# A change to a kernel

A Trainium2 kernel in raw Bass. Each change is traced through the code before it is run; then its result is given, and at the end why.

## The kernel

This version passes the check below. Parts that the changes do not touch are left out, as marked.

~~~python
import numpy as np
import concourse.bass as bass
from concourse import mybir
from contextlib import ExitStack
F32 = mybir.dt.float32
F32R = mybir.dt.float32r
BF16 = mybir.dt.bfloat16
F16 = mybir.dt.float16
ALU = mybir.AluOpType
ACT = mybir.ActivationFunctionType
AX = mybir.AxisListType
ds = bass.ds
P = 128
BATCH, SEQ, DM = 2, 2048, 128
TOK = BATCH * SEQ
HEADS, KV, HD, LAT = 8, 2, 128, 32
REP = HEADS // KV
HID = 512
FFN_W, FFN_COLS = {}, 0
for _name, _in, _out in (("w1", DM, HID), ("w2", DM, HID), ("h1", HID, HID), ("h2", HID, HID), ("w3", HID, DM)):
    FFN_W[_name] = (FFN_COLS, _in // 128, _out)
    FFN_COLS += _in // 128 * _out
EPS = 1e-5
GT = 512
TPG = GT // P
GROUPS = TOK // GT
QG = SEQ // GT
KT = SEQ // P
VW = LAT + 1
VPARTS = 3
VC = VPARTS * VW
SROWS = 3 * LAT
SCALE = float(HD) ** -0.5
NEG = -1e30
PSHIFT = 14.0 * float(np.log(2.0))
STORES = 2 * KV + 3
class Chain:
    def __init__(self, eng, sem, base=0):
        self.eng, self.sem, self.base, self.n = eng, sem, base, 0
# ... lines 40 to 43 left out
def layer(nc, x, wqT, wkd, wvd, wkuT, wvuT, wo, ffn_w, s1, s2, sh1, sh2, s3, out):
    q_dram = nc.dram_tensor("q_parts", [2, HEADS * LAT, TOK], F32, kind="Internal").ap()
    k_dram = nc.dram_tensor("k_parts", [2, KV * LAT, TOK], F32, kind="Internal").ap()
    v_dram = nc.dram_tensor("v_parts", [P, KV, TOK // P, VC], BF16, kind="Internal").ap()
    with ExitStack() as keep:
        sb = lambda name, shape, dt: keep.enter_context(nc.sbuf_tensor(name, shape, dt))
        W = {}
        W["ident"] = sb("ident", [P, P], F32)
# ... lines 52 to 61 left out
        W["s1"], W["s2"], W["sh1"], W["sh2"] = (sb("scale_" + n, [P, 4], F32) for n in ("w1", "w2", "h1", "h2"))
        W["s3"] = sb("scale_w3", [P, 1], F32)
        W["y"] = sb("y_lat", [P, BATCH * KT, HEADS * LAT], F32)
        prepare(nc, W, x, wqT, wkd, wvd, wkuT, wvuT, wo, ffn_w, s1, s2, sh1, sh2, s3,
                q_dram, k_dram, v_dram)
        attend(nc, W, ffn_w, q_dram, k_dram, v_dram)
        finish(nc, W, out)
def prepare(nc, W, x, wqT, wkd, wvd, wkuT, wvuT, wo, ffn_w, s1, s2, sh1, sh2, s3,
            q_dram, k_dram, v_dram):
    with ExitStack() as ctx:
        sb = lambda name, shape, dt: ctx.enter_context(nc.sbuf_tensor(name, shape, dt))
        sem = lambda name: ctx.enter_context(nc.semaphore(name))
        psum = lambda name, shape: ctx.enter_context(nc.psum_tensor(name, shape, F32))
# ... lines 75 to 84 left out
        rstd = [sb(f"rstd{u}", [P, TPG], F32) for u in range(2)]
        xn = [sb(f"xn{u}", [P, TPG, DM], F32) for u in range(2)]
        xnT = [sb(f"xnT{u}", [P, GT], F32) for u in range(2)]
        qh = [sb(f"qh{u}", [P, KV, GT], F32R) for u in range(2)]
        ql = [sb(f"ql{u}", [P, KV, GT], F32R) for u in range(2)]
        kh = [sb(f"kh{u}", [KV * LAT, GT], F32R) for u in range(2)]
        kl = [sb(f"kl{u}", [KV * LAT, GT], F32R) for u in range(2)]
        vp = [sb(f"vp{u}", [P, KV, TPG, VC], BF16) for u in range(2)]
        vf = [sb(f"vf{u}", [P, KV, TPG, LAT], F32) for u in range(2)]
        zeros = sb("zeros", [P, KV, TPG, LAT], F32)
        held = sb("held", [P, 1], F32)
        psT = psum("psT", [P, GT])
        psK = psum("psK", [P, GT])
        psQ = [psum(f"psQ{c}", [P, GT]) for c in range(KV)]
        psV = psum("psV", [P, TPG, KV * LAT])
        psA = psum("psA", [P, KV, P])
        psW = psum("psW", [P, KV, P])
        w_loaded = sem("w_loaded")
        ffn_loaded = sem("ffn_loaded")
        consts = sem("consts")
        x_loaded = sem("x_loaded")
        mv_ready = sem("mv_ready")
        rstd_ready = sem("rstd_ready")
        xn_ready = sem("xn_ready")
        t_ready = sem("t_ready")
        xnT_ready = sem("xnT_ready")
# ... lines 111 to 114 left out
        lo_ready = sem("lo_ready")
        v_ready = sem("v_ready")
        vf_ready = sem("vf_ready")
        stored = [sem(f"stored{u}") for u in range(2)]
        d1 = sem("dve_chain")
        p1 = sem("pool_chain")
        v_chain = sem("v_chain")
        X_LOADS = 4
        XT = TOK // P // X_LOADS
        def load_x(sp, n):
            tiles = slice(n * XT, (n + 1) * XT)
            sp.dma_start(W["x"][:, tiles, :], x[n * XT * P:(n + 1) * XT * P, :].rearrange("(t p) d -> p t d", p=P))\
              .then_inc(x_loaded, 16)
        with nc.Block() as block:
            @block.sync
            def _(sp):
                load_x(sp, 0)
                sp.dma_start(wq_sb[:, :, :], wqT.rearrange("(h d) m -> d h m", d=HD)).then_inc(w_loaded, 16)
                sp.dma_start(wku[:, :], wkuT).then_inc(w_loaded, 16)
                sp.dma_start(wkd_sb[:, :], wkd).then_inc(w_loaded, 16)
                sp.dma_start(wvd_sb[:, :], wvd).then_inc(w_loaded, 16)
                sp.dma_start(wo_sb[:, :, :], wo.rearrange("(h d) m -> d h m", d=HD)).then_inc(w_loaded, 16)
                sp.wait_ge(consts, 1)
                for r in range(REP):
                    sp.dma_start(wvu_pad[:, r, r, :], wvuT).then_inc(w_loaded, 16)
                for n in range(1, X_LOADS):
                    load_x(sp, n)
                for n, s in (("s1", s1), ("s2", s2), ("sh1", sh1), ("sh2", sh2), ("s3", s3)):
                    sp.dma_start(W[n][:, :], s).then_inc(ffn_loaded, 16)
                with sp.Fori(0, GROUPS // 2) as i:
                    for u in range(2):
                        tok = ds(sp.snap((2 * i + u) * GT), GT)
                        tiles = ds(sp.snap((2 * i + u) * TPG), TPG)
                        sp.wait_ge(lo_ready, 3 * (2 * i + u + 2))
                        for c in range(KV):
                            sp.dma_start(q_dram[1, c * P:(c + 1) * P, tok], ql[u][:, c, :].bitcast(F32))\
                              .then_inc(stored[u], 16)
                            sp.dma_start(q_dram[0, c * P:(c + 1) * P, tok], qh[u][:, c, :].bitcast(F32))\
                              .then_inc(stored[u], 16)
                        sp.dma_start(k_dram[0, :, tok], kh[u][:, :].bitcast(F32)).then_inc(stored[u], 16)
                        sp.dma_start(k_dram[1, :, tok], kl[u][:, :].bitcast(F32)).then_inc(stored[u], 16)
                        sp.wait_ge(v_ready, 2 * i + u + 1)
                        sp.dma_start(v_dram[:, :, tiles, :], vp[u][:, :, :, :]).then_inc(stored[u], 16)
                for u in range(2):
                    sp.wait_ge(stored[u], STORES * 16 * (GROUPS // 2 + 1))
                sp.wait_ge(ffn_loaded, 16 * 5)
            @block.gpsimd
            def _(pool):
                pool.memset(wvu_pad[:, :, :, :], 0.0).then_inc(consts, 1)
                pool.memset(W["mhalf"][:, :], -0.5)
                pool.memset(W["eps"][:, :], EPS)
                pool.memset(W["ones"][:, :], 1.0)
                pool.memset(W["w_cut"][:, :], 0.0)
                pool.memset(zeros[:, :, :, :], 0.0)
                pool.memset(W["ident"][:, :], 0.0).then_inc(p1, 1)
                pool.wait_ge(p1, 1)
                pool.affine_select(out=W["ident"][:, :], in_=W["ident"][:, :], compare_op=ALU.not_equal, fill=1.0,
                                   base=0, pattern=[[-1, P]], channel_multiplier=1).then_inc(p1, 1)
                pool.wait_ge(p1, 2)
                pool.tensor_copy(W["identb"][:, :], W["ident"][:, :]).then_inc(consts, 1)
                def rstd_of(j, u):
                    pool.wait_ge(mv_ready, j + 1)
                    pool.tensor_tensor(ve[u][:, :], mv[u][:, :, 1], W["eps"][:, :], ALU.add).then_inc(p1, 1)
                    pool.wait_ge(p1, 2 + j + 1)
                    pool.tensor_tensor(rstd[u][:, :], ve[u][:, :], W["mhalf"][:, :], ALU.pow).then_inc(rstd_ready, 1)
                rstd_of(0, 0)
                with pool.Fori(0, GROUPS // 2) as i:
                    for u in range(2):
                        j = 2 * i + u
                        rstd_of(j + 1, 1 - u)
                        pool.wait_ge(vf_ready, 1 + j + 1)
                        v = vf[u][:, :, :, :]
                        part = [vp[u][:, :, :, VW * n:VW * n + LAT] for n in range(VPARTS)]
                        link = Chain(pool, v_chain, 4 * j)
                        link(pool.tensor_tensor(part[0], v, zeros[:, :, :, :], ALU.add))
                        link(pool.tensor_tensor(v, v, part[0], ALU.subtract))
                        link(pool.tensor_tensor(part[1], v, zeros[:, :, :, :], ALU.add))
                        link(pool.tensor_tensor(v, v, part[1], ALU.subtract))
                        pool.tensor_tensor(part[2], v, zeros[:, :, :, :], ALU.add).then_inc(v_ready, 1)
            @block.scalar
            def _(act):
                act.sem_inc(vf_ready, 1)
                act.wait_ge(qw_ready, 1)
                act.activation(q_w[:, :, :], psA[:, :, :], ACT.Copy).then_inc(w_ready, 1)
                act.wait_ge(qw_ready, 2)
                act.activation(W["wo_eff"][:, :, :], psW[:, :, :], ACT.Copy).then_inc(w_ready, 1)
                with act.Fori(0, GROUPS // 2) as i:
                    for u in range(2):
                        j = 2 * i + u
                        act.wait_ge(t_ready, j + 1)
                        act.activation(xnT[u][:, :], psT[:, :], ACT.Copy).then_inc(xnT_ready, 1)
                        act.wait_ge(stored[u], STORES * 16 * (i + 1))
                        act.wait_ge(proj_ready, 4 * j + 1)
                        act.activation(kh[u][:, :], psK[0:KV * LAT, :], ACT.Copy).then_inc(hi_ready, 1)
                        for c in range(KV):
                            act.wait_ge(proj_ready, 4 * j + 2 + c)
                            act.activation(qh[u][:, c, :], psQ[c][:, :], ACT.Copy).then_inc(hi_ready, 1)
                        act.wait_ge(proj_ready, 4 * j + 4)
                        act.activation(vf[u][:, :, :, :], psV[:, :, :].rearrange("p t (c l) -> p c t l", c=KV),
                                       ACT.Copy).then_inc(vf_ready, 1)
            @block.vector
            def _(dve):
                for u in range(2):
                    dve.memset(vp[u][:, :, :, :], 0.0).then_inc(d1, 1)
                dve.wait_ge(d1, 2)
                for u in range(2):
                    dve.memset(vp[u][:, :, :, LAT:LAT + 1], 1.0).then_inc(d1, 1)
                dve.wait_ge(d1, 4)
                for u in range(2):
                    dve.sem_inc(stored[u], STORES * 16)
                dve.sem_inc(lo_ready, 3)
                def x_tile(j, t):
                    return W["x"][:, ds(j % GROUPS * TPG + t, 1), :].rearrange("p o d -> p (o d)")
                def moments(j, i, u):
                    for t in range(TPG):
                        last = dve.bn_stats(bst[u][:, t, :], x_tile(j, t))
                    last.then_inc(d1, 1)
                    dve.wait_ge(d1, 4 + j + 1)
                    dve.memset(held[:, :], 0.0)
                    for t in range(TPG):
                        last = dve.bn_aggr(mv[u][:, t, :], bst[u][:, t, :])
                    last.then_inc(mv_ready, 1)
                def normalise(j, u):
                    dve.wait_ge(mv_ready, j + 1)
                    dve.wait_ge(rstd_ready, j + 1)
                    for t in range(TPG):
                        last = dve.tensor_scalar(xn[u][:, t, :], x_tile(j, t), mv[u][:, t, 0:1],
                                                 rstd[u][:, t:t + 1], ALU.subtract, ALU.mult)
                    last.then_inc(xn_ready, 1)
                dve.wait_ge(x_loaded, 16 * X_LOADS)
                moments(0, 0, 0)
                normalise(0, 0)
                with dve.Fori(0, GROUPS // 2) as i:
                    for u in range(2):
                        j = 2 * i + u
                        moments(j + 1, i + u, 1 - u)
                        dve.wait_ge(hi_ready, 3 * j + 1)
                        dve.tensor_tensor(kl[u][:, :], psK[0:KV * LAT, :], kh[u][:, :].bitcast(F32), ALU.subtract)\
                           .then_inc(lo_ready, 1)
                        normalise(j + 1, 1 - u)
                        for c in range(KV):
                            dve.wait_ge(hi_ready, 3 * j + 2 + c)
                            dve.tensor_tensor(ql[u][:, c, :], psQ[c][:, :], qh[u][:, c, :].bitcast(F32),
                                              ALU.subtract).then_inc(lo_ready, 1)
            @block.tensor
            def _(pe):
                pe.wait_ge(w_loaded, 16 * 9)
                for h in range(HEADS):
                    c, r = divmod(h, REP)
                    last = pe.matmul(psA[:, c, r * LAT:(r + 1) * LAT], wq_sb[:, h, :], wku[:, :],
                                     start=True, stop=True)
                last.then_inc(qw_ready, 1)
                for c in range(KV):
                    for r in range(REP):
                        last = pe.matmul(psW[:, c, :], wvu_pad[:, r, :, :].rearrange("p a l -> p (a l)"),
                                         wo_sb[:, c * REP + r, :], start=(r == 0), stop=(r == REP - 1))
                last.then_inc(qw_ready, 1)
                pe.wait_ge(consts, 2)
                pe.wait_ge(w_ready, 1)
                with pe.Fori(0, GROUPS // 2) as i:
                    for u in range(2):
                        j = 2 * i + u
                        pe.wait_ge(xn_ready, j + 1)
                        for t in range(TPG):
                            last = pe.transpose(psT[:, t * P:(t + 1) * P], xn[u][:, t, :], W["ident"][:, :])
                        last.then_inc(t_ready, 1)
                        pe.wait_ge(xnT_ready, j + 1)
                        pe.wait_ge(lo_ready, 3 * j + 1)
                        pe.matmul(psK[0:KV * LAT, :], wkd_sb[:, :], xnT[u][:, :], start=True, stop=True)\
                          .then_inc(proj_ready, 1)
                        for c in range(KV):
                            pe.wait_ge(lo_ready, 3 * j + 2 + c)
                            pe.matmul(psQ[c][:, :], q_w[:, c, :], xnT[u][:, :], start=True, stop=True)\
                              .then_inc(proj_ready, 1)
                        pe.wait_ge(vf_ready, j + 1)
                        for t in range(TPG):
                            last = pe.matmul(psV[:, t, :], xnT[u][:, t * P:(t + 1) * P], wvd_sb[:, :],
                                             start=True, stop=True)
                        last.then_inc(proj_ready, 1)
LAG = 3
NP_BUF = 5
JOBS = BATCH * QG
LEAD = 28
TURN = 2
POOL_SHARE = 0.88
# ... lines 300 to 302 left out
        self.tiles, at = [], 0
# ... lines 304 to 309 left out
        self.last = first + 2 == TPG * (self.g + 1)
PAIRS = [Pair(job, first) for job in range(JOBS) for first in range(0, TPG * (job % QG + 1), 2)]
STEPS = len(PAIRS)
TAIL = STEPS
CHUNKS = [(job, t, c, GT if c < job % QG else (t + 1) * P)
          for job in range(JOBS) for t in range(TPG) for c in range(job % QG + 1)]
NCH = len(CHUNKS)
SHARE = [[LEAD + n for n in range(NCH) if min(n // 2, STEPS) == p or (p == TAIL and n // 2 == STEPS - 1)]
# ... lines 318 to 321 left out
TURNS = [[(n // NCH, CHUNKS[n % NCH][0]) for p in range(STEPS + 1) for n in SHARE[p]
          if ends_job(n) and min(p + TURN, TAIL) == step] for step in range(STEPS + 1)]
PRE_TURNS = [CHUNKS[n][0] for n in range(LEAD) if ends_job(n)]
# ... lines 325 to 327 left out
def rest_columns(k):
    width = PAIRS[k % STEPS].width
    cut = int(width * POOL_SHARE) // 64 * 64
    return slice(0, cut), slice(cut, width)
def ended(p):
    return PAIRS[p].job if 0 <= p < STEPS and PAIRS[p].last else None
def ended_before(p):
    return sum(1 for m in range(p) if ended(m) is not None)
def attend(nc, W, ffn_w, q_dram, k_dram, v_dram):
    with ExitStack() as ctx:
        sb = lambda name, shape, dt: ctx.enter_context(nc.sbuf_tensor(name, shape, dt))
        sem = lambda name: ctx.enter_context(nc.semaphore("a_" + name))
        psum = lambda name, shape: ctx.enter_context(nc.psum_tensor(name, shape, F32))
        qs = [sb(f"qs{e}", [P, SEQ], F32R) for e in range(BATCH)]
        ks = [sb(f"ks{e}", [P, SEQ], F32R) for e in range(BATCH)]
        vs = [sb(f"vs{e}", [P, KT, VC], BF16) for e in range(BATCH)]
        prob = [sb(f"prob{n}", [P, 2 * GT], F32) for n in range(NP_BUF)]
        rest = [sb(f"rest{n}", [P, 2 * GT], F16) for n in range(NP_BUF)]
        acc_sb = [sb(f"acc_sb{n}", [VC, GT], F32) for n in range(2)]
        mask_q = sb("mask_q", [P, P], BF16)
        mask_k = sb("mask_k", [P, P], BF16)
        shift = sb("shift", [P, 1], F32)
        mpart = [sb(f"mpart{n}", [P, TPG, QG], F32) for n in range(2)]
        nmax = sb("nmax", [P, TPG], F32)
        mcols = sb("mcols", [P, TPG, P], BF16)
        sums = sb("sums", [P, TPG, VW], F32)
        rden = sb("rden", [P, TPG], F32)
        s_max = [psum(f"s_max{n}", [P, GT]) for n in range(2)]
        s_t = [psum(f"s_t{n}", [P, 2 * GT]) for n in range(2)]
        acc = psum("acc", [P, GT])
        misc = psum("misc", [P, TPG, P])
        turned_max = misc[:, :, :].rearrange("p t q -> p (t q)").bitcast(BF16)[:, 0:GT]
        qk_loaded = [sem(f"qk_loaded{e}") for e in range(BATCH)]
        v_loaded = [sem(f"v_loaded{e}") for e in range(BATCH)]
        consts = sem("consts")
        pool_chain = sem("pool_chain")
        dve_start = sem("dve_start")
        w_loaded = sem("w_loaded")
        w_hi_ready, w_lo_ready, cut_noted = sem("w_hi_ready"), sem("w_lo_ready"), sem("cut_noted")
        smax_ready = sem("smax_ready")
# ... lines 368 to 382 left out
        FREE_MAX, FREE_ST, FREE_P, FREE_ACC, FREE_Y = 2, 2, NP_BUF, 1, 1
# ... lines 384 to 389 left out
        def heads(body):
            def run(eng):
                with eng.Fori(0, HEADS - 1) as h:
                    body(h, False)
                body(HEADS - 1, True)
            return run
        def take_rest(eng, k, number, columns, done):
            n = k % NP_BUF
            eng.wait_ge(exp_done, FREE_ST + number + 1)
            eng.tensor_tensor(rest[n][:, columns], prob[n][:, columns],
                              prob[n][:, :].bitcast(BF16)[:, 1::2][:, columns], ALU.subtract).then_inc(done, 1)
        with nc.Block() as block:
            @block.sync
            def _(sp):
                def load_qk(h, e):
                    tok = slice(e * SEQ, (e + 1) * SEQ)
                    for n, part in enumerate((0, 0, 1)):
                        sp.dma_start(qs[e][n * LAT:(n + 1) * LAT, :].bitcast(F32),
                                     q_dram[part, ds(h * LAT, LAT), tok]).then_inc(qk_loaded[e], 16)
                    for n, part in enumerate((0, 1, 0)):
                        sp.dma_start(ks[e][n * LAT:(n + 1) * LAT, :].bitcast(F32),
                                     k_dram[part, ds(h // REP * LAT, LAT), tok]).then_inc(qk_loaded[e], 16)
                def load_v(h, e):
                    sp.dma_start(vs[e][:, :, :], v_dram[:, ds(h // REP, 1), e * KT:(e + 1) * KT, :]
                                 .rearrange("p o t c -> p (o t) c")).then_inc(v_loaded[e], 16)
                def load_w(h):
                    sp.dma_start(W["w_raw"][:, :], ffn_w[:, ds(h * (FFN_COLS // HEADS), FFN_COLS // HEADS)])\
                      .then_inc(w_loaded, 16)
                for e in range(BATCH):
                    load_qk(0, e)
                for e in range(BATCH):
                    load_v(0, e)
                load_w(0)
                with sp.Fori(0, HEADS - 1) as h:
                    sp.wait_ge(w_lo_ready, h + 1)
                    load_w(h + 1)
                    for e in range(BATCH):
                        sp.wait_ge(st_ready, h * STEPS + STEPS // BATCH * (e + 1))
                        load_qk(h + 1, e)
                        sp.wait_ge(pv_done, FREE_P + h * STEPS + STEPS // BATCH * (e + 1))
                        load_v(h + 1, e)
            @block.gpsimd
            def _(pool):
                link = Chain(pool, pool_chain)
                link(pool.memset(mask_q[:, :], 0.0))
                link(pool.affine_select(out=mask_q[:, :], in_=mask_q[:, :], compare_op=ALU.is_ge, fill=NEG,
                                        base=0, pattern=[[-1, P]], channel_multiplier=1))
                link(pool.memset(mask_k[:, :], 0.0))
                link(pool.affine_select(out=mask_k[:, :], in_=mask_k[:, :], compare_op=ALU.is_ge, fill=NEG,
                                        base=0, pattern=[[1, P]], channel_multiplier=-1))
                pool.sem_inc(consts, 1)
                for k in range(LAG):
                    take_rest(pool, k, k, rest_columns(k)[0], rest_pool)
                def body(h, last):
                    for p in range(STEPS):
                        k = pair_at(p + LAG, last)
                        if k is not None:
                            take_rest(pool, k, h * STEPS + k, rest_columns(k)[0], rest_pool)
                        if p == 2:
                            pool.wait_ge(w_hi_ready, h + 1)
                            part = ds(h * (FFN_COLS // HEADS), FFN_COLS // HEADS)
                            pool.tensor_tensor(W["w_lo"][:, part], W["w_raw"][:, :],
                                               W["w_hi"][:, part].bitcast(F32), ALU.subtract)\
                                .then_inc(w_lo_ready, 1)
                heads(body)(pool)
            @block.scalar
            def _(act):
                act.sem_inc(exp_done, FREE_ST)
                act.sem_inc(acc_copied, FREE_ACC)
                def mrow(job, number):
                    e, g = divmod(job, QG)
                    act.wait_ge(turn_ready, number + 1)
                    act.activation(qs[e][SROWS:P, g * GT:(g + 1) * GT], turned_max[SROWS:P, :], ACT.Copy)\
                       .then_inc(mrow_ready, 1)
                def exponentials(k, number):
                    width = PAIRS[k % STEPS].width
                    act.wait_ge(st_ready, number + 1)
                    act.wait_ge(pv_done, number + 1)
                    act.activation(prob[k % NP_BUF][:, 0:width], s_t[k % 2][:, 0:width], ACT.Exp,
                                   bias=shift[:, 0:1], scale=SCALE).then_inc(exp_done, 1)
                def body(h, last):
                    for p in range(STEPS + 1):
                        if p < STEPS and (k := pair_at(p + LAG, last)) is not None:
                            exponentials(k, h * STEPS + k)
                        for job, number in turns(p, h, last):
                            mrow(job, number)
                        if (job := ended(p)) is not None:
                            act.wait_ge(pv_done, FREE_P + h * STEPS + p + 1)
                            act.activation(acc_sb[job % 2][:, :], acc[0:VC, :], ACT.Copy).then_inc(acc_copied, 1)
                        if p == 0:
                            part = ds(h * (FFN_COLS // HEADS), FFN_COLS // HEADS)
                            act.wait_ge(w_loaded, 16 * (h + 1))
                            act.activation(W["w_hi"][:, part], W["w_raw"][:, :], ACT.Copy)\
                               .then_inc(w_hi_ready, 1)
                act.wait_ge(consts, 2)
                for job in PRE_TURNS:
                    mrow(job, job)
                for k in range(LAG):
                    exponentials(k, k)
                heads(body)(act)
            @block.vector
            def _(dve):
                for e in range(BATCH):
                    dve.memset(ks[e][SROWS:P, :].bitcast(F32), 0.0).then_inc(dve_start, 1)
                dve.memset(mcols[:, :, :], 0.0)
                dve.memset(shift[:, :], PSHIFT).then_inc(dve_start, 1)
                dve.wait_ge(dve_start, 3)
                for e in range(BATCH):
                    dve.memset(ks[e][SROWS:SROWS + 2, :].bitcast(F32), 1.0).then_inc(dve_start, 1)
                dve.wait_ge(dve_start, 5)
                dve.sem_inc(consts, 1)
                dve.sem_inc(max_done, FREE_MAX)
                dve.sem_inc(y_read, FREE_Y)
                def maximum(n, h):
# ... lines 504 to 553 left out
            def _(pe):
# ... lines 555 to 631 left out
                            turned = turned + 1
                        if p < STEPS:
                            multiply(p, h)
                pe.wait_ge(consts, 2)
                for n in range(LEAD + TURN):
                    if n < LEAD:
                        scores_q(n, 0)
# ... lines 639 to 643 left out
def finish(nc, W, out):
    with ExitStack() as ctx:
        sb = lambda name, shape, dt: ctx.enter_context(nc.sbuf_tensor(name, shape, dt))
        sem = lambda name: ctx.enter_context(nc.semaphore("f_" + name))
        psum = lambda name, shape: ctx.enter_context(nc.psum_tensor(name, shape, F32))
        MT = HID // P
# ... lines 650 to 657 left out
        xn = sb("f_xn", [P, TPG, DM], F32)
# ... lines 659 to 665 left out
        on = sb("f_on", [P, TPG, DM], F32)
# ... lines 667 to 683 left out
        nrm_ready, x1_ready, xn_ready = sem("nrm_ready"), sem("x1_ready"), sem("xn_ready")
# ... lines 685 to 690 left out
        stored = [sem(f"stored{u}") for u in two]
        cut_found, cut_counted, cut_known = sem("cut_found"), sem("cut_counted"), sem("cut_known")
        HIGHS, LOWS_DVE, LOWS_POOL = 3 * MT, MT // 2 + 2 * MT, MT // 2
# ... lines 694 to 706 left out
            def _(sp):
                def load_y(j, u):
                    sp.dma_start(ys[u][:, :, :], W["y"][:, ds(j % GROUPS * TPG, TPG), :]).then_inc(y_loaded[u], 16)
                for j in range(4):
                    if j >= 2:
                        sp.wait_ge(y_turned, KV * (j - 1))
                    load_y(j, j % 2)
                def body(i, j, u):
                    sp.wait_ge(y_turned, KV * (j + 3))
                    load_y(j + 4, u)
                    sp.wait_ge(res_ready, 1 + j + 1)
                    sp.dma_start(out[ds(j * GT, GT), :].rearrange("(t p) d -> p t d", p=P), res[1 - u][:, :, :])\
                      .then_inc(stored[1 - u], 16)
                groups(sp, body)
                for u in two:
                    sp.wait_ge(y_loaded[u], 16 * (2 + GROUPS // 2))
                sp.wait_ge(stored[0], 16 * (2 + GROUPS // 2))
                sp.wait_ge(stored[1], 16 * (1 + GROUPS // 2))
# ... lines 725 to 728 left out
                def rstd_of(n, count):
                    pool.wait_ge(mv_ready[n], count)
                    pool.tensor_tensor(ve[n][:, :], mv[n][:, :, 1], W["eps"][:, :], ALU.add).then_inc(pc[n], 1)
                    pool.wait_ge(pc[n], count)
                    pool.tensor_tensor(rstd[n][:, :], ve[n][:, :], W["mhalf"][:, :], ALU.pow).then_inc(rs[n], 1)
# ... lines 734 to 754 left out
                def body(i, j, u):
                    low(j, 0)
                    low(j, 1)
                    rstd_of("a", 1 + j + 1)
                    add_attention(j + 1)
                    rstd_of("o", j + 1)
                    rstd_of("b", 1 + j + 1)
                    add_ffn(j, i, u)
# ... lines 763 to 816 left out
                def moments(n, count, src):
                    for t in range(TPG):
                        last = dve.bn_stats(stats[n][:, t, :], src(t))
                    last.then_inc(st[n], 1)
                    dve.wait_ge(st[n], count)
                    dve.memset(held[n][:, :], 0.0)
                    for t in range(TPG):
                        last = dve.bn_aggr(mv[n][:, t, :], stats[n][:, t, :])
                    last.then_inc(mv_ready[n], 1)
                def normalise(n, count, dst, src, done):
                    dve.wait_ge(mv_ready[n], count)
                    dve.wait_ge(rs[n], count)
                    for t in range(TPG):
                        last = dve.tensor_scalar(dst[:, t, :], src(t), mv[n][:, t, 0:1],
                                                 rstd[n][:, t:t + 1], ALU.subtract, ALU.mult)
                    last.then_inc(done, 1)
# ... lines 833 to 988 left out
def kernel(L0_attn_x, L0_attn_wq, L0_attn_wk_down, L0_attn_wv_down, L0_attn_wk_up, L0_attn_wv_up, L0_attn_wo,
# ... lines 990 to 995 left out
    tiles = lambda w: np.asarray(w).T.reshape(-1, P, np.asarray(w).shape[0]).transpose(1, 0, 2).reshape(P, -1)
# ... lines 997 to 999 left out
        "wo": f(L0_attn_wo), "ffn_w": np.concatenate([tiles(w) for w in (L0_ffn_w1_w, L0_ffn_w2_w, L0_ffn_h1_w,
                                                                  L0_ffn_h2_w, L0_ffn_w3_w)], axis=1), "s1": column(L0_ffn_w1_s), "s2": column(L0_ffn_w2_s),
# ... lines 1002 to 1004 left out
    aps = {n: nc.dram_tensor("in_" + n, a.shape, F32, kind="ExternalInput").ap() for n, a in ins.items()}
    out = nc.dram_tensor("out_0", (TOK, DM), F32, kind="ExternalOutput").ap()
# ... lines 1007 to 1010 left out
~~~

## The check

Each version is built for the chip and then run in the instruction-level simulator with its race detector on. The run must end, and the outputs must be finite and agree with the reference within bounds. A version can fail by a data race, a semaphore race, a deadlock, NaN or inf, wrong values, a read of memory that it has not written, or a refusal by the build. The simulator fills memory that was never written with NaN and refuses most reads of bytes that still belong to an earlier tile.

## Change 1, to the kernel above

~~~diff
--- before.py
+++ after.py
@@ -62,11 +62,39 @@
         W["s1"], W["s2"], W["sh1"], W["sh2"] = (sb("scale_" + n, [P, 4], F32) for n in ("w1", "w2", "h1", "h2"))
         W["s3"] = sb("scale_w3", [P, 1], F32)
         W["y"] = sb("y_lat", [P, BATCH * KT, HEADS * LAT], F32)
-        prepare(nc, W, x, wqT, wkd, wvd, wkuT, wvuT, wo, ffn_w, s1, s2, sh1, sh2, s3,
-                q_dram, k_dram, v_dram)
-        attend(nc, W, ffn_w, q_dram, k_dram, v_dram)
+        with ExitStack() as stay:
+            sa = lambda name, shape, dt: stay.enter_context(nc.sbuf_tensor(name, shape, dt))
+            A = {}
+            A["qs"] = [sa(f"qs{e}", [P, SEQ], F32R) for e in range(BATCH)]
+            A["ks"] = [sa(f"ks{e}", [P, SEQ], F32R) for e in range(BATCH)]
+            A["vs"] = [sa(f"vs{e}", [P, KT, VC], BF16) for e in range(BATCH)]
+            A["mask_q"] = sa("mask_q", [P, P], BF16)
+            A["mask_k"] = sa("mask_k", [P, P], BF16)
+            A["shift"] = sa("shift", [P, 1], F32)
+            A["mcols"] = sa("mcols", [P, TPG, P], BF16)
+            for n in ("qh", "ql"):
+                A[n] = [sa(f"{n}{u}", [P, KV, GT], F32R) for u in range(2)]
+            for n in ("kh", "kl"):
+                A[n] = [sa(f"{n}{u}", [KV * LAT, GT], F32R) for u in range(2)]
+            A["vp"] = [sa(f"vp{u}", [P, KV, TPG, VC], BF16) for u in range(2)]
+            for name in ("qk_loaded", "v_loaded", "latents_stored"):
+                A[name] = [stay.enter_context(nc.semaphore(f"{name}{n}")) for n in range(2)]
+            prepare(nc, W, A, x, wqT, wkd, wvd, wkuT, wvuT, wo, ffn_w, s1, s2, sh1, sh2, s3,
+                    q_dram, k_dram, v_dram)
+            attend(nc, W, A, ffn_w, q_dram, k_dram, v_dram)
         finish(nc, W, out)
-def prepare(nc, W, x, wqT, wkd, wvd, wkuT, wvuT, wo, ffn_w, s1, s2, sh1, sh2, s3,
+def load_qk(sp, A, q_dram, k_dram, h, e):
+    tok = slice(e * SEQ, (e + 1) * SEQ)
+    for n, part in enumerate((0, 0, 1)):
+        sp.dma_start(A["qs"][e][n * LAT:(n + 1) * LAT, :].bitcast(F32),
+                     q_dram[part, ds(h * LAT, LAT), tok]).then_inc(A["qk_loaded"][e], 16)
+    for n, part in enumerate((0, 1, 0)):
+        sp.dma_start(A["ks"][e][n * LAT:(n + 1) * LAT, :].bitcast(F32),
+                     k_dram[part, ds(h // REP * LAT, LAT), tok]).then_inc(A["qk_loaded"][e], 16)
+def load_v(sp, A, v_dram, h, e):
+    sp.dma_start(A["vs"][e][:, :, :], v_dram[:, ds(h // REP, 1), e * KT:(e + 1) * KT, :]
+                 .rearrange("p o t c -> p (o t) c")).then_inc(A["v_loaded"][e], 16)
+def prepare(nc, W, A, x, wqT, wkd, wvd, wkuT, wvuT, wo, ffn_w, s1, s2, sh1, sh2, s3,
             q_dram, k_dram, v_dram):
     with ExitStack() as ctx:
         sb = lambda name, shape, dt: ctx.enter_context(nc.sbuf_tensor(name, shape, dt))
@@ -85,15 +113,11 @@
         rstd = [sb(f"rstd{u}", [P, TPG], F32) for u in range(2)]
         xn = [sb(f"xn{u}", [P, TPG, DM], F32) for u in range(2)]
         xnT = [sb(f"xnT{u}", [P, GT], F32) for u in range(2)]
-        qh = [sb(f"qh{u}", [P, KV, GT], F32R) for u in range(2)]
-        ql = [sb(f"ql{u}", [P, KV, GT], F32R) for u in range(2)]
-        kh = [sb(f"kh{u}", [KV * LAT, GT], F32R) for u in range(2)]
-        kl = [sb(f"kl{u}", [KV * LAT, GT], F32R) for u in range(2)]
-        vp = [sb(f"vp{u}", [P, KV, TPG, VC], BF16) for u in range(2)]
+        qh, ql, kh, kl, vp = (A[n] for n in ("qh", "ql", "kh", "kl", "vp"))
         vf = [sb(f"vf{u}", [P, KV, TPG, LAT], F32) for u in range(2)]
         zeros = sb("zeros", [P, KV, TPG, LAT], F32)
         held = sb("held", [P, 1], F32)
-        psT = psum("psT", [P, GT])
+        psT = [psum(f"psT{u}", [P, GT]) for u in range(2)]
         psK = psum("psK", [P, GT])
         psQ = [psum(f"psQ{c}", [P, GT]) for c in range(KV)]
         psV = psum("psV", [P, TPG, KV * LAT])
@@ -102,7 +126,7 @@
         w_loaded = sem("w_loaded")
         ffn_loaded = sem("ffn_loaded")
         consts = sem("consts")
-        x_loaded = sem("x_loaded")
+        x_loaded = [sem(f"x_loaded{n}") for n in range(2)]
         mv_ready = sem("mv_ready")
         rstd_ready = sem("rstd_ready")
         xn_ready = sem("xn_ready")
@@ -115,16 +139,17 @@
         lo_ready = sem("lo_ready")
         v_ready = sem("v_ready")
         vf_ready = sem("vf_ready")
-        stored = [sem(f"stored{u}") for u in range(2)]
+        stored = A["latents_stored"]
         d1 = sem("dve_chain")
+        d2 = sem("dve_ones")
         p1 = sem("pool_chain")
         v_chain = sem("v_chain")
-        X_LOADS = 4
-        XT = TOK // P // X_LOADS
+        mask_chain = sem("mask_chain")
+        X_CUTS = (0, 2 * TPG, TOK // P)
         def load_x(sp, n):
-            tiles = slice(n * XT, (n + 1) * XT)
-            sp.dma_start(W["x"][:, tiles, :], x[n * XT * P:(n + 1) * XT * P, :].rearrange("(t p) d -> p t d", p=P))\
-              .then_inc(x_loaded, 16)
+            a, b = X_CUTS[n], X_CUTS[n + 1]
+            sp.dma_start(W["x"][:, a:b, :], x[a * P:b * P, :].rearrange("(t p) d -> p t d", p=P))\
+              .then_inc(x_loaded[n], 16)
         with nc.Block() as block:
             @block.sync
             def _(sp):
@@ -137,26 +162,29 @@
                 sp.wait_ge(consts, 1)
                 for r in range(REP):
                     sp.dma_start(wvu_pad[:, r, r, :], wvuT).then_inc(w_loaded, 16)
-                for n in range(1, X_LOADS):
-                    load_x(sp, n)
+                load_x(sp, 1)
                 for n, s in (("s1", s1), ("s2", s2), ("sh1", sh1), ("sh2", sh2), ("s3", s3)):
                     sp.dma_start(W[n][:, :], s).then_inc(ffn_loaded, 16)
-                with sp.Fori(0, GROUPS // 2) as i:
-                    for u in range(2):
-                        tok = ds(sp.snap((2 * i + u) * GT), GT)
-                        tiles = ds(sp.snap((2 * i + u) * TPG), TPG)
-                        sp.wait_ge(lo_ready, 3 * (2 * i + u + 2))
-                        for c in range(KV):
-                            sp.dma_start(q_dram[1, c * P:(c + 1) * P, tok], ql[u][:, c, :].bitcast(F32))\
-                              .then_inc(stored[u], 16)
-                            sp.dma_start(q_dram[0, c * P:(c + 1) * P, tok], qh[u][:, c, :].bitcast(F32))\
-                              .then_inc(stored[u], 16)
-                        sp.dma_start(k_dram[0, :, tok], kh[u][:, :].bitcast(F32)).then_inc(stored[u], 16)
-                        sp.dma_start(k_dram[1, :, tok], kl[u][:, :].bitcast(F32)).then_inc(stored[u], 16)
-                        sp.wait_ge(v_ready, 2 * i + u + 1)
-                        sp.dma_start(v_dram[:, :, tiles, :], vp[u][:, :, :, :]).then_inc(stored[u], 16)
-                for u in range(2):
-                    sp.wait_ge(stored[u], STORES * 16 * (GROUPS // 2 + 1))
+                for e in range(BATCH):
+                    with sp.Fori(e * QG // 2, (e + 1) * QG // 2) as i:
+                        for u in range(2):
+                            tok = ds(sp.snap((2 * i + u) * GT), GT)
+                            tiles = ds(sp.snap((2 * i + u) * TPG), TPG)
+                            sp.wait_ge(lo_ready, 3 * (2 * i + u + 2))
+                            for c in range(KV):
+                                sp.dma_start(q_dram[1, c * P:(c + 1) * P, tok], ql[u][:, c, :].bitcast(F32))\
+                                  .then_inc(stored[u], 16)
+                                sp.dma_start(q_dram[0, c * P:(c + 1) * P, tok], qh[u][:, c, :].bitcast(F32))\
+                                  .then_inc(stored[u], 16)
+                            sp.dma_start(k_dram[0, :, tok], kh[u][:, :].bitcast(F32)).then_inc(stored[u], 16)
+                            sp.dma_start(k_dram[1, :, tok], kl[u][:, :].bitcast(F32)).then_inc(stored[u], 16)
+                            sp.wait_ge(v_ready, 2 * i + u + 1)
+                            sp.dma_start(v_dram[:, :, tiles, :], vp[u][:, :, :, :]).then_inc(stored[u], 16)
+                    if e == 0:
+                        for u in range(2):
+                            sp.wait_ge(stored[u], STORES * 16 * (QG // 2 + 1))
+                        load_qk(sp, A, q_dram, k_dram, 0, 0)
+                        load_v(sp, A, v_dram, 0, 0)
                 sp.wait_ge(ffn_loaded, 16 * 5)
             @block.gpsimd
             def _(pool):
@@ -172,25 +200,31 @@
                                    base=0, pattern=[[-1, P]], channel_multiplier=1).then_inc(p1, 1)
                 pool.wait_ge(p1, 2)
                 pool.tensor_copy(W["identb"][:, :], W["ident"][:, :]).then_inc(consts, 1)
+                link = Chain(pool, mask_chain)
+                link(pool.memset(A["mask_q"][:, :], 0.0))
+                link(pool.affine_select(out=A["mask_q"][:, :], in_=A["mask_q"][:, :], compare_op=ALU.is_ge, fill=NEG,
+                                        base=0, pattern=[[-1, P]], channel_multiplier=1))
+                link(pool.memset(A["mask_k"][:, :], 0.0))
+                link(pool.affine_select(out=A["mask_k"][:, :], in_=A["mask_k"][:, :], compare_op=ALU.is_ge, fill=NEG,
+                                        base=0, pattern=[[1, P]], channel_multiplier=-1))
                 def rstd_of(j, u):
                     pool.wait_ge(mv_ready, j + 1)
                     pool.tensor_tensor(ve[u][:, :], mv[u][:, :, 1], W["eps"][:, :], ALU.add).then_inc(p1, 1)
                     pool.wait_ge(p1, 2 + j + 1)
                     pool.tensor_tensor(rstd[u][:, :], ve[u][:, :], W["mhalf"][:, :], ALU.pow).then_inc(rstd_ready, 1)
                 rstd_of(0, 0)
+                rstd_of(1, 1)
                 with pool.Fori(0, GROUPS // 2) as i:
                     for u in range(2):
                         j = 2 * i + u
-                        rstd_of(j + 1, 1 - u)
+                        rstd_of(j + 2, u)
                         pool.wait_ge(vf_ready, 1 + j + 1)
                         v = vf[u][:, :, :, :]
                         part = [vp[u][:, :, :, VW * n:VW * n + LAT] for n in range(VPARTS)]
-                        link = Chain(pool, v_chain, 4 * j)
-                        link(pool.tensor_tensor(part[0], v, zeros[:, :, :, :], ALU.add))
+                        link = Chain(pool, v_chain, 2 * j)
                         link(pool.tensor_tensor(v, v, part[0], ALU.subtract))
                         link(pool.tensor_tensor(part[1], v, zeros[:, :, :, :], ALU.add))
-                        link(pool.tensor_tensor(v, v, part[1], ALU.subtract))
-                        pool.tensor_tensor(part[2], v, zeros[:, :, :, :], ALU.add).then_inc(v_ready, 1)
+                        pool.tensor_tensor(part[2], v, part[1], ALU.subtract).then_inc(v_ready, 1)
             @block.scalar
             def _(act):
                 act.sem_inc(vf_ready, 1)
@@ -198,20 +232,24 @@
                 act.activation(q_w[:, :, :], psA[:, :, :], ACT.Copy).then_inc(w_ready, 1)
                 act.wait_ge(qw_ready, 2)
                 act.activation(W["wo_eff"][:, :, :], psW[:, :, :], ACT.Copy).then_inc(w_ready, 1)
+                def xnT_out(j, u):
+                    act.wait_ge(t_ready, j + 1)
+                    act.activation(xnT[u][:, :], psT[u][:, :], ACT.Copy).then_inc(xnT_ready, 1)
+                xnT_out(0, 0)
                 with act.Fori(0, GROUPS // 2) as i:
                     for u in range(2):
                         j = 2 * i + u
-                        act.wait_ge(t_ready, j + 1)
-                        act.activation(xnT[u][:, :], psT[:, :], ACT.Copy).then_inc(xnT_ready, 1)
                         act.wait_ge(stored[u], STORES * 16 * (i + 1))
                         act.wait_ge(proj_ready, 4 * j + 1)
                         act.activation(kh[u][:, :], psK[0:KV * LAT, :], ACT.Copy).then_inc(hi_ready, 1)
+                        xnT_out(j + 1, 1 - u)
                         for c in range(KV):
                             act.wait_ge(proj_ready, 4 * j + 2 + c)
                             act.activation(qh[u][:, c, :], psQ[c][:, :], ACT.Copy).then_inc(hi_ready, 1)
                         act.wait_ge(proj_ready, 4 * j + 4)
-                        act.activation(vf[u][:, :, :, :], psV[:, :, :].rearrange("p t (c l) -> p c t l", c=KV),
-                                       ACT.Copy).then_inc(vf_ready, 1)
+                        v = psV[:, :, :].rearrange("p t (c l) -> p c t l", c=KV)
+                        act.activation(vf[u][:, :, :, :], v, ACT.Copy)
+                        act.activation(vp[u][:, :, :, 0:LAT], v, ACT.Copy).then_inc(vf_ready, 1)
             @block.vector
             def _(dve):
                 for u in range(2):
@@ -225,7 +263,7 @@
                 dve.sem_inc(lo_ready, 3)
                 def x_tile(j, t):
                     return W["x"][:, ds(j % GROUPS * TPG + t, 1), :].rearrange("p o d -> p (o d)")
-                def moments(j, i, u):
+                def moments(j, u):
                     for t in range(TPG):
                         last = dve.bn_stats(bst[u][:, t, :], x_tile(j, t))
                     last.then_inc(d1, 1)
@@ -241,17 +279,28 @@
                         last = dve.tensor_scalar(xn[u][:, t, :], x_tile(j, t), mv[u][:, t, 0:1],
                                                  rstd[u][:, t:t + 1], ALU.subtract, ALU.mult)
                     last.then_inc(xn_ready, 1)
-                dve.wait_ge(x_loaded, 16 * X_LOADS)
-                moments(0, 0, 0)
-                normalise(0, 0)
+                for e in range(BATCH):
+                    dve.memset(A["ks"][e][SROWS:P, :].bitcast(F32), 0.0).then_inc(d2, 1)
+                dve.memset(A["mcols"][:, :, :], 0.0)
+                dve.memset(A["shift"][:, :], PSHIFT)
+                dve.wait_ge(d2, BATCH)
+                for e in range(BATCH):
+                    dve.memset(A["ks"][e][SROWS:SROWS + 2, :].bitcast(F32), 1.0)
+                dve.wait_ge(x_loaded[0], 16)
+                for j in range(2):
+                    moments(j, j)
+                for j in range(2):
+                    normalise(j, j)
+                dve.wait_ge(x_loaded[1], 16)
                 with dve.Fori(0, GROUPS // 2) as i:
                     for u in range(2):
                         j = 2 * i + u
-                        moments(j + 1, i + u, 1 - u)
+                        moments(j + 2, u)
                         dve.wait_ge(hi_ready, 3 * j + 1)
                         dve.tensor_tensor(kl[u][:, :], psK[0:KV * LAT, :], kh[u][:, :].bitcast(F32), ALU.subtract)\
                            .then_inc(lo_ready, 1)
-                        normalise(j + 1, 1 - u)
+                        dve.wait_ge(t_ready, j + 1)
+                        normalise(j + 2, u)
                         for c in range(KV):
                             dve.wait_ge(hi_ready, 3 * j + 2 + c)
                             dve.tensor_tensor(ql[u][:, c, :], psQ[c][:, :], qh[u][:, c, :].bitcast(F32),
@@ -271,17 +320,20 @@
                 last.then_inc(qw_ready, 1)
                 pe.wait_ge(consts, 2)
                 pe.wait_ge(w_ready, 1)
+                def turn(j, u):
+                    pe.wait_ge(xn_ready, j + 1)
+                    for t in range(TPG):
+                        last = pe.transpose(psT[u][:, t * P:(t + 1) * P], xn[u][:, t, :], W["ident"][:, :])
+                    last.then_inc(t_ready, 1)
+                turn(0, 0)
                 with pe.Fori(0, GROUPS // 2) as i:
                     for u in range(2):
                         j = 2 * i + u
-                        pe.wait_ge(xn_ready, j + 1)
-                        for t in range(TPG):
-                            last = pe.transpose(psT[:, t * P:(t + 1) * P], xn[u][:, t, :], W["ident"][:, :])
-                        last.then_inc(t_ready, 1)
                         pe.wait_ge(xnT_ready, j + 1)
                         pe.wait_ge(lo_ready, 3 * j + 1)
                         pe.matmul(psK[0:KV * LAT, :], wkd_sb[:, :], xnT[u][:, :], start=True, stop=True)\
                           .then_inc(proj_ready, 1)
+                        turn(j + 1, 1 - u)
                         for c in range(KV):
                             pe.wait_ge(lo_ready, 3 * j + 2 + c)
                             pe.matmul(psQ[c][:, :], q_w[:, c, :], xnT[u][:, :], start=True, stop=True)\
@@ -333,23 +385,19 @@
     return PAIRS[p].job if 0 <= p < STEPS and PAIRS[p].last else None
 def ended_before(p):
     return sum(1 for m in range(p) if ended(m) is not None)
-def attend(nc, W, ffn_w, q_dram, k_dram, v_dram):
+def attend(nc, W, A, ffn_w, q_dram, k_dram, v_dram):
     with ExitStack() as ctx:
         sb = lambda name, shape, dt: ctx.enter_context(nc.sbuf_tensor(name, shape, dt))
         sem = lambda name: ctx.enter_context(nc.semaphore("a_" + name))
         psum = lambda name, shape: ctx.enter_context(nc.psum_tensor(name, shape, F32))
-        qs = [sb(f"qs{e}", [P, SEQ], F32R) for e in range(BATCH)]
-        ks = [sb(f"ks{e}", [P, SEQ], F32R) for e in range(BATCH)]
-        vs = [sb(f"vs{e}", [P, KT, VC], BF16) for e in range(BATCH)]
+        qs, ks, vs, mask_q, mask_k, shift, mcols = (A[n] for n in ("qs", "ks", "vs", "mask_q", "mask_k", "shift",
+                                                                   "mcols"))
+        qk_loaded, v_loaded = A["qk_loaded"], A["v_loaded"]
         prob = [sb(f"prob{n}", [P, 2 * GT], F32) for n in range(NP_BUF)]
         rest = [sb(f"rest{n}", [P, 2 * GT], F16) for n in range(NP_BUF)]
         acc_sb = [sb(f"acc_sb{n}", [VC, GT], F32) for n in range(2)]
-        mask_q = sb("mask_q", [P, P], BF16)
-        mask_k = sb("mask_k", [P, P], BF16)
-        shift = sb("shift", [P, 1], F32)
         mpart = [sb(f"mpart{n}", [P, TPG, QG], F32) for n in range(2)]
         nmax = sb("nmax", [P, TPG], F32)
-        mcols = sb("mcols", [P, TPG, P], BF16)
         sums = sb("sums", [P, TPG, VW], F32)
         rden = sb("rden", [P, TPG], F32)
         s_max = [psum(f"s_max{n}", [P, GT]) for n in range(2)]
@@ -357,11 +405,6 @@
         acc = psum("acc", [P, GT])
         misc = psum("misc", [P, TPG, P])
         turned_max = misc[:, :, :].rearrange("p t q -> p (t q)").bitcast(BF16)[:, 0:GT]
-        qk_loaded = [sem(f"qk_loaded{e}") for e in range(BATCH)]
-        v_loaded = [sem(f"v_loaded{e}") for e in range(BATCH)]
-        consts = sem("consts")
-        pool_chain = sem("pool_chain")
-        dve_start = sem("dve_start")
         w_loaded = sem("w_loaded")
         w_hi_ready, w_lo_ready, cut_noted = sem("w_hi_ready"), sem("w_lo_ready"), sem("cut_noted")
         smax_ready = sem("smax_ready")
@@ -401,43 +444,24 @@
         with nc.Block() as block:
             @block.sync
             def _(sp):
-                def load_qk(h, e):
-                    tok = slice(e * SEQ, (e + 1) * SEQ)
-                    for n, part in enumerate((0, 0, 1)):
-                        sp.dma_start(qs[e][n * LAT:(n + 1) * LAT, :].bitcast(F32),
-                                     q_dram[part, ds(h * LAT, LAT), tok]).then_inc(qk_loaded[e], 16)
-                    for n, part in enumerate((0, 1, 0)):
-                        sp.dma_start(ks[e][n * LAT:(n + 1) * LAT, :].bitcast(F32),
-                                     k_dram[part, ds(h // REP * LAT, LAT), tok]).then_inc(qk_loaded[e], 16)
-                def load_v(h, e):
-                    sp.dma_start(vs[e][:, :, :], v_dram[:, ds(h // REP, 1), e * KT:(e + 1) * KT, :]
-                                 .rearrange("p o t c -> p (o t) c")).then_inc(v_loaded[e], 16)
                 def load_w(h):
                     sp.dma_start(W["w_raw"][:, :], ffn_w[:, ds(h * (FFN_COLS // HEADS), FFN_COLS // HEADS)])\
                       .then_inc(w_loaded, 16)
-                for e in range(BATCH):
-                    load_qk(0, e)
-                for e in range(BATCH):
-                    load_v(0, e)
+                for u in range(2):
+                    sp.wait_ge(A["latents_stored"][u], STORES * 16 * (GROUPS // 2 + 1))
+                load_qk(sp, A, q_dram, k_dram, 0, 1)
+                load_v(sp, A, v_dram, 0, 1)
                 load_w(0)
                 with sp.Fori(0, HEADS - 1) as h:
                     sp.wait_ge(w_lo_ready, h + 1)
                     load_w(h + 1)
                     for e in range(BATCH):
                         sp.wait_ge(st_ready, h * STEPS + STEPS // BATCH * (e + 1))
-                        load_qk(h + 1, e)
+                        load_qk(sp, A, q_dram, k_dram, h + 1, e)
                         sp.wait_ge(pv_done, FREE_P + h * STEPS + STEPS // BATCH * (e + 1))
-                        load_v(h + 1, e)
+                        load_v(sp, A, v_dram, h + 1, e)
             @block.gpsimd
             def _(pool):
-                link = Chain(pool, pool_chain)
-                link(pool.memset(mask_q[:, :], 0.0))
-                link(pool.affine_select(out=mask_q[:, :], in_=mask_q[:, :], compare_op=ALU.is_ge, fill=NEG,
-                                        base=0, pattern=[[-1, P]], channel_multiplier=1))
-                link(pool.memset(mask_k[:, :], 0.0))
-                link(pool.affine_select(out=mask_k[:, :], in_=mask_k[:, :], compare_op=ALU.is_ge, fill=NEG,
-                                        base=0, pattern=[[1, P]], channel_multiplier=-1))
-                pool.sem_inc(consts, 1)
                 for k in range(LAG):
                     take_rest(pool, k, k, rest_columns(k)[0], rest_pool)
                 def body(h, last):
@@ -481,7 +505,6 @@
                             act.wait_ge(w_loaded, 16 * (h + 1))
                             act.activation(W["w_hi"][:, part], W["w_raw"][:, :], ACT.Copy)\
                                .then_inc(w_hi_ready, 1)
-                act.wait_ge(consts, 2)
                 for job in PRE_TURNS:
                     mrow(job, job)
                 for k in range(LAG):
@@ -489,15 +512,6 @@
                 heads(body)(act)
             @block.vector
             def _(dve):
-                for e in range(BATCH):
-                    dve.memset(ks[e][SROWS:P, :].bitcast(F32), 0.0).then_inc(dve_start, 1)
-                dve.memset(mcols[:, :, :], 0.0)
-                dve.memset(shift[:, :], PSHIFT).then_inc(dve_start, 1)
-                dve.wait_ge(dve_start, 3)
-                for e in range(BATCH):
-                    dve.memset(ks[e][SROWS:SROWS + 2, :].bitcast(F32), 1.0).then_inc(dve_start, 1)
-                dve.wait_ge(dve_start, 5)
-                dve.sem_inc(consts, 1)
                 dve.sem_inc(max_done, FREE_MAX)
                 dve.sem_inc(y_read, FREE_Y)
                 def maximum(n, h):
@@ -632,7 +646,6 @@
                             turned = turned + 1
                         if p < STEPS:
                             multiply(p, h)
-                pe.wait_ge(consts, 2)
                 for n in range(LEAD + TURN):
                     if n < LEAD:
                         scores_q(n, 0)
~~~

### Trace

1. Hunks, in order.
- `layer`: new scope `stay`, dictionary `A` with qs, ks, vs, masks, shift, mcols, qh, ql, kh, kl, vp; semaphores `qk_loaded`, `v_loaded`, `latents_stored`. `load_qk` and `load_v` become module functions.
- `prepare` allocation: buffers taken from `A`; `psT` doubled; `x_loaded` split in two; new `d2`, `mask_chain`.
- SP: one second x load; store loop split by batch; loads of head 0, batch 0 issued early; final waits on `stored` removed.
- Pool: masks built here; rstd two groups ahead; v split loses two operations.
- ACT: `xnT_out` one group ahead; part 0 of `vp` written by ACT.
- DVE: attend's constants set here; moments and normalise two groups ahead, new wait on `t_ready`.
- PE: `turn` one group ahead.
- `attend`: constants and `consts` waits removed; SP waits on `latents_stored`.

2. PSUM. psT0, psT1, psK, psQ0 and psQ1 are 2 KiB each; psV, psA and psW are 1 KiB each. With a bank each that is 8 of 8 banks, and packed it is 13 KiB. Were psV and psA to share a bank, ACT's read of psA ends before `pe.wait_ge(w_ready, 1)` lets PE reach psV. Both layouts fit.

3. SBUF per partition. `A` holds qs 16384, ks 16384, vs 6336, masks 512, shift 4, mcols 1024, qh and ql 16384, kh and kl 8192, vp 3168: 68388 bytes. The visible W includes x 16384 and y 32768; w_hi and w_lo appear to be 22528 each (FFN_COLS = 5632), w_raw 2816. With small items W is near 99 KB. Attend adds prob 20480, rest 10240, acc_sb 4096 and under 1 KB more. The estimate is about 203 KB against about 212,800 bytes usable. The allocations at lines 52 to 61 are left out, so this is no exact total, but it leaves about 10 KB. Prepare adds less than attend does.

4. Do the x loads cover their readers? `X_CUTS` is (0, 8, 32). Groups 0 and 1 read tiles 0 to 7 after `x_loaded[0]` reaches 16. Loop trips start after `x_loaded[1]` reaches 16. At j=7, `x_tile(9, t)` wraps to group 1. Each load has its own semaphore, so partial counts cannot mix.

5. Statistics. Moments run for 0, 1, then 2 to 9. `d1` has 4 from the memsets, and the waits 5, 6, ..., 14 match one increment each. At j=0 `moments(2, 0)` overwrites mv[0]; Pool's read for group 0 is finished because `normalise(0,0)` waited `rstd_ready` 1. Pool's `rstd_of(2,0)` overwrites rstd[0] after `mv_ready` 3, which DVE signals behind `normalise(0,0)`. At j=7 Pool waits `mv_ready` 10 and DVE waits `rstd_ready` 10; both counts are produced. `p1` waits 3, 4, ..., 12 after its first two increments.

6. Could normalise overwrite an xn still being transposed? `normalise(2,0)` follows `dve.wait_ge(t_ready, 1)`, set by the last transpose of `turn(0,0)`. At j=7 the wait is 8 and guards xn[1], read by `turn(7,1)`. The line covers each trip.

7. psT and xnT. At j, PE waits `xnT_ready` j+1, issues psK, then `turn(j+1, 1-u)`. psT[1-u] was last read for group j-1, already counted. ACT writes xnT[1-u] after `t_ready` j+2; the tensor page of the Trainium skill says MATMULs complete in program order, so PE's psV matmuls of j-1 have finished with that buffer. At j=7 `turn(8,0)` needs `xn_ready` 9 of 10, and ACT needs `t_ready` 9 of 9.

8. Is there a cycle? For j=0: ACT's kh needs psK(0); PE's turn(1) needs the prologue's normalise(1); ACT then copies xnT(1), and qh follows psQ(0). DVE's normalise(2) needs Pool's rstd(2), which Pool does before waiting for vf. For j=3: turn(4) needs normalise(4), run in DVE trip 2 between kl(2) and ql(2); that needs Pool past vf(1), and vf(1) needs only group 1 projections. PE's psK(3) needs `lo_ready` 10 = 3+6+1, kl(2). No edge points forward, and j=7 repeats this.

9. The v path. ACT has waited `stored[u]` 112(i+1), which at i=0 is DVE's increment after both memset rounds of vp, and later includes the earlier vp store. So writing `vp[..., 0:LAT]` collides with neither. vf is written first without an increment, vp second with one; the Trainium skill gives ACT's queue as strict FIFO, and both operations run on one datapath in order. Pool reads both after `vf_ready` j+2. PE's next psV waits `vf_ready` j+1, which includes both ACT reads of psV. The subtraction in Pool reads the real part 0, then part 1 is rounded and `v - part[1]` gives part 2: the same decomposition. The old fifth operation only rounded that difference.

10. v_chain. Base 2j with two links gives increments to 2j+2 each trip. `Chain.__call__` is left out; the old base 4j with four links shows one increment per link. The mask chain has its own semaphore from zero with four links. Every operand is SBUF, legal for Pool.

11. Early loads. STORES is 7, and the stores per group are 4+2+1 = 7. After trips i=0,1 the total is 112+224 = 336, and the wait is 7·16·3 = 336. SP has issued nothing further, so only full completion meets it. The loads read tokens 0 to 2047 and v tiles 0 to 15; later stores write tokens from 2048 and tiles from 16. ks loads fill rows 0 to 95, while DVE memsets rows 96 to 127, and `d2` orders the ones in rows 96 and 97 after the zeros.

12. Removed end waits. Stores of groups 4 to 7 may be in flight when attend starts. Their sources live in `A` until after attend, and SP waits 112·5 = 560 on both semaphores before the batch 1 loads. Hence finish cannot reuse those bytes under a store. Batch 0 rows for later heads were covered by 336.

13. Attend's constants. Masks, shift and mcols are written in the earlier Block, where the removed `consts` waits gave way to the Block boundary. W["wo_eff"], W["ident"] and W["w_cut"] already cross Blocks that way. The implementation of that boundary is not printed. PE's waits on `qk_loaded` are in left-out lines; counts per load stay 6 and 1 increments of 16, with the same order per batch.

14. Weighing. The riskiest access is ACT's direct write into vp[u], closed by `act.wait_ge(stored[u], STORES * 16 * (i + 1))`; next is normalise into xn[u], closed by the `t_ready` wait. Remaining doubt lies in the hidden SBUF sizes and the Block boundary. The forecast is a pass.

Verdict before the run: it passes the check (chance of passing: 85 in 100).

### Result

The version passed the check.

## Why change 1 passed

A near version failed with a data race:

~~~text
RaceCondition: Single-core race (core 0)
WRITE(mpart0) without proper synchronization with prior op READ(ql1) that updates latents_stored1 to 496, but this WRITE only waited on latents_stored1 >= 448. The prior op is SDMA packets on HWDGE queue of SP (qSPDynamicHW) engines 0,1,2,3,4,5,6,7,8,9,10,11,12,13,14,15 (#73 on engine 0).
Prior Instruction I-234 :  SP DMACopy out=[dt.float32@q_parts_set:R[SP_tmp_232][[4096, 128], [1, 512]], R64[SP_bcreg1_lo:SP_bcreg1_hi]] in=[dt.float32@ql1_set+512:[[1024, 128], [1, 512]], R64[SP_bcreg1_lo:SP_bcreg1_hi]] queue=qSPDynamicHW mode=Copy oob_is_err=True cce_op=AluOpType.bypass single_packet=False ant_dge_precooked=True  update:S[latents_stored1]+=16
[cut]
~~~

From that version to this one:

~~~diff
--- before.py
+++ after.py
@@ -73,4 +73,9 @@
             A["shift"] = sa("shift", [P, 1], F32)
             A["mcols"] = sa("mcols", [P, TPG, P], BF16)
+            for n in ("qh", "ql"):
+                A[n] = [sa(f"{n}{u}", [P, KV, GT], F32R) for u in range(2)]
+            for n in ("kh", "kl"):
+                A[n] = [sa(f"{n}{u}", [KV * LAT, GT], F32R) for u in range(2)]
+            A["vp"] = [sa(f"vp{u}", [P, KV, TPG, VC], BF16) for u in range(2)]
             for name in ("qk_loaded", "v_loaded", "latents_stored"):
                 A[name] = [stay.enter_context(nc.semaphore(f"{name}{n}")) for n in range(2)]
@@ -109,9 +114,5 @@
         xn = [sb(f"xn{u}", [P, TPG, DM], F32) for u in range(2)]
         xnT = [sb(f"xnT{u}", [P, GT], F32) for u in range(2)]
-        qh = [sb(f"qh{u}", [P, KV, GT], F32R) for u in range(2)]
-        ql = [sb(f"ql{u}", [P, KV, GT], F32R) for u in range(2)]
-        kh = [sb(f"kh{u}", [KV * LAT, GT], F32R) for u in range(2)]
-        kl = [sb(f"kl{u}", [KV * LAT, GT], F32R) for u in range(2)]
-        vp = [sb(f"vp{u}", [P, KV, TPG, VC], BF16) for u in range(2)]
+        qh, ql, kh, kl, vp = (A[n] for n in ("qh", "ql", "kh", "kl", "vp"))
         vf = [sb(f"vf{u}", [P, KV, TPG, LAT], F32) for u in range(2)]
         zeros = sb("zeros", [P, KV, TPG, LAT], F32)
~~~

The fragile place is the end of `prepare`. This change removes SP's closing waits for `STORES * 16 * (GROUPS // 2 + 1)`, so the last latent stores can still be reading SBUF when `attend` starts.

In the near version `ql` was allocated inside `prepare` and freed there, so `mpart0` took those bytes. The message names the READ of `ql1` that brings `latents_stored1` to 496. The numbers fit the code: ACT's last `act.wait_ge(stored[u], STORES * 16 * (i + 1))` gives 7·16·4 = 448. The first three stores of group 7 add 48 to that; the third, `ql[u][:, c, :]` with c = 1, is the one that reaches 496, which agrees with the printed offset 512. The write to `mpart0` had waited only for 448.

Here qh, ql, kh, kl and vp are entered on `stay`, as in `A[n] = [sa(f"{n}{u}", [P, KV, GT], F32R) for u in range(2)]`, so no buffer of `attend` can take their bytes. Before `stay` closes, SP waits for 560 on both semaphores. That also covers batch 1's loads from DRAM.

The deciding rule comes from the message: bytes may be reused after a wait that covers the DMA's own increment, and a wait for 448 does not cover the one to 496. The Trainium skill on DMA agrees that only the full count shows completion. In the original kernel SP's closing waits gave that protection.

On a chip. No chip run of this version is shown, and a pass in the simulator leaves that open.

The trace in hindsight. The forecast was right. Step 12 decided it: storage in `A` until after `attend`, plus the wait for 560.

Two statements are false. Step 12 says "Stores of groups 4 to 7 may be in flight". ACT's wait for 448 at i = 3 covers groups 4 and 5, so only those of groups 6 and 7 can be. Step 8 says "vf(1) needs only group 1 projections". ACT first runs `xnT_out(2, 0)`, which needs `turn(2, 0)` and `normalise(2, 0)`; the latter is in DVE trip 0, so there is still no cycle.

The pass settles the SBUF fit and the Block boundary in the simulator. Step 3 estimated unseen W sizes, and steps 10 and 13 rested partly on left-out code.

To carry over. When a phase's closing DMA waits are moved into the next phase, check that every source buffer of the stores stays allocated until the moved wait, and compare the last count already waited for with the increment of each remaining store.
